# FFN gather path reworked: the residual add moves from VectorE into the indirect gather DMAs, with the 0.5 factor folded into the expert output copy

A Trainium2 kernel in raw Bass, reviewed for correctness before it was run.

## The reference

~~~python
import numpy as np
import jax
import jax.numpy as jnp
def _softmax(x, axis=-1):
    return jax.nn.softmax(x, axis=axis)
def _gelu(x):
    return jax.nn.gelu(x, approximate=True)
def _silu(x):
    return jax.nn.silu(x)
def _sigmoid(x):
    return jax.nn.sigmoid(x)
def _layernorm(x, axis=-1, eps=1e-05):
    m = jnp.mean(x, axis=axis, keepdims=True)
    v = jnp.var(x, axis=axis, keepdims=True)
    return (x - m) / jnp.sqrt(v + eps)
def _scatter_add(tgt, idx, src, axis=0):
    return tgt.at[idx].add(src)
def _segment_sum(src, seg, n):
    return jax.ops.segment_sum(src, seg, n)
kernel_name = 'mk_macaron_d1_jaxref_r4_98a085'
def setup_inputs(seed: int=0):
    np.random.seed(seed)
    _w = jnp.asarray
    def _L0_attn_setup():
        import jax, jax.numpy as jnp
        import numpy as np
        B, T = (4, 512)
        D_MODEL = 256
        N_HEADS = 8
        HEAD_DIM = 64
        KV_LRANK = 64
        def _orthogonalize_per_head(w):
            chunks = w.reshape(N_HEADS, HEAD_DIM, D_MODEL)
            def ns(m):
                A = m @ m.T
                Bm = 1.5 * jnp.eye(HEAD_DIM, dtype=m.dtype) - 0.5 * A
                return Bm @ m
            return jax.vmap(ns)(chunks).reshape(w.shape)
        key = jax.random.key(seed)
        ks = jax.random.split(key, 6)
        def lin(k, out_dim, in_dim):
            bound = 1.0 / np.sqrt(in_dim)
            return jax.random.uniform(k, (out_dim, in_dim), jnp.float32, -bound, bound)
        Wq = _orthogonalize_per_head(lin(ks[0], N_HEADS * HEAD_DIM, D_MODEL))
        return {'x': jax.random.normal(ks[1], (B, T, D_MODEL), jnp.float32), 'Wq': Wq, 'Wkv_down': lin(ks[2], KV_LRANK, D_MODEL), 'Wk_up': lin(ks[3], N_HEADS * HEAD_DIM, KV_LRANK), 'Wv_up': lin(ks[4], N_HEADS * HEAD_DIM, KV_LRANK), 'Wo': lin(ks[5], D_MODEL, N_HEADS * HEAD_DIM)}
    _L0_attn_in = _L0_attn_setup()
    def _L0_ffn_setup():
        import jax, jax.numpy as jnp
        import numpy as np
        B, S, H, I, E = (2, 1024, 256, 128, 8)
        key = jax.random.key(seed)
        ks = jax.random.split(key, 5)
        scale_h = 1.0 / np.sqrt(H)
        scale_i = 1.0 / np.sqrt(I)
        return {'hidden_states': jax.random.normal(ks[0], (B, S, H), dtype=jnp.float32), 'gate_w': jax.random.normal(ks[1], (E, H), dtype=jnp.float32) * scale_h, 'w_gate': jax.random.normal(ks[2], (E, I, H), dtype=jnp.float32) * scale_h, 'w_up': jax.random.normal(ks[3], (E, I, H), dtype=jnp.float32) * scale_h, 'w_down': jax.random.normal(ks[4], (E, H, I), dtype=jnp.float32) * scale_i}
    _L0_ffn_in = _L0_ffn_setup()
    _d = {'L0_attn_x': _L0_attn_in['x'], 'L0_attn_Wq': _L0_attn_in['Wq'], 'L0_attn_Wkv_down': _L0_attn_in['Wkv_down'], 'L0_attn_Wk_up': _L0_attn_in['Wk_up'], 'L0_attn_Wv_up': _L0_attn_in['Wv_up'], 'L0_attn_Wo': _L0_attn_in['Wo'], 'L0_ffn_gate_w': _L0_ffn_in['gate_w'], 'L0_ffn_w_gate': _L0_ffn_in['w_gate'], 'L0_ffn_w_up': _L0_ffn_in['w_up'], 'L0_ffn_w_down': _L0_ffn_in['w_down']}
    _x0 = _d['L0_attn_x']
    _d['L0_attn_x'] = jax.random.normal(jax.random.fold_in(jax.random.key(seed), 1), (4, 1024, 256), dtype=_x0.dtype)
    del _x0
    return _d
def reference(L0_attn_x, L0_attn_Wq, L0_attn_Wkv_down, L0_attn_Wk_up, L0_attn_Wv_up, L0_attn_Wo, L0_ffn_gate_w, L0_ffn_w_gate, L0_ffn_w_up, L0_ffn_w_down):
    def _L0_attn_ref(x, Wq, Wkv_down, Wk_up, Wv_up, Wo):
        import jax, jax.numpy as jnp
        import numpy as np
        B, T = (4, 512)
        D_MODEL = 256
        N_HEADS = 8
        HEAD_DIM = 64
        KV_LRANK = 64
        def _orthogonalize_per_head(w):
            chunks = w.reshape(N_HEADS, HEAD_DIM, D_MODEL)
            def ns(m):
                A = m @ m.T
                Bm = 1.5 * jnp.eye(HEAD_DIM, dtype=m.dtype) - 0.5 * A
                return Bm @ m
            return jax.vmap(ns)(chunks).reshape(w.shape)
        b, t, _ = x.shape
        q = (x @ Wq.T).reshape(b, t, N_HEADS, HEAD_DIM)
        kv_latent = x @ Wkv_down.T
        k = (kv_latent @ Wk_up.T).reshape(b, t, N_HEADS, HEAD_DIM)
        v = (kv_latent @ Wv_up.T).reshape(b, t, N_HEADS, HEAD_DIM)
        scale = HEAD_DIM ** (-0.5)
        scores = jnp.einsum('bqhd,bkhd->bhqk', q, k) * scale
        attn = jax.nn.softmax(scores, axis=-1)
        out = jnp.einsum('bhqk,bkhd->bqhd', attn, v)
        out = out.reshape(b, t, N_HEADS * HEAD_DIM)
        return out @ Wo.T
    def _L0_ffn_ref(hidden_states, gate_w, w_gate, w_up, w_down):
        import jax, jax.numpy as jnp
        import numpy as np
        B, S, H, I, E = (2, 1024, 256, 128, 8)
        b, s, h = hidden_states.shape
        x = hidden_states.reshape(-1, h)
        logits = x @ gate_w.T
        top_v = jnp.max(logits, axis=-1)
        sel = jnp.argmax(logits, axis=-1)
        rw = jax.nn.sigmoid(top_v)
        out = jnp.zeros_like(x)
        n_exp = gate_w.shape[0]
        for e in range(n_exp):
            mask = (sel == e).astype(x.dtype)
            xs = x * (rw * mask)[:, None]
            g = xs @ w_gate[e].T
            u = xs @ w_up[e].T
            out = out + u * jax.nn.silu(g) @ w_down[e].T
        return out.reshape(b, s, h)
    x = L0_attn_x
    x = x + 0.5 * _L0_ffn_ref(_layernorm(x, axis=-1), L0_ffn_gate_w, L0_ffn_w_gate, L0_ffn_w_up, L0_ffn_w_down)
    x = x + _L0_attn_ref(_layernorm(x, axis=-1), L0_attn_Wq, L0_attn_Wkv_down, L0_attn_Wk_up, L0_attn_Wv_up, L0_attn_Wo)
    x = x + 0.5 * _L0_ffn_ref(_layernorm(x, axis=-1), L0_ffn_gate_w, L0_ffn_w_gate, L0_ffn_w_up, L0_ffn_w_down)
    return x
_drawn_inputs = setup_inputs
def setup_inputs(seed=0):
    import zlib
    import numpy as np
    out = dict(_drawn_inputs(seed))
    spreads = {}
    factors = {'L0_attn_Wq': 3.989,
     'L0_attn_Wkv_down': 4.05,
     'L0_attn_Wk_up': 3.821,
     'L0_attn_Wv_up': 3.5,
     'L0_attn_Wo': 3.448}
    for name, (base, spread) in spreads.items():
        noise = np.random.default_rng([zlib.crc32(name.encode()), seed]).standard_normal(out[name].shape)
        drawn = base * np.exp(spread * noise) if base else spread * noise
        out[name] = jnp.asarray(drawn.astype(out[name].dtype))
    for name, factor in factors.items():
        out[name] = (out[name] * factor).astype(out[name].dtype)
    return out
~~~

## The kernel before

This version passed the check below.

Parts that the change does not touch are left out, as marked.

~~~python
from contextlib import ExitStack
import concourse.bass as bass
from concourse import mybir
from concourse.alu_op_type import AluOpType as ALU
ACT = mybir.ActivationFunctionType
F32 = mybir.dt.float32
BF16 = mybir.dt.bfloat16
F32R = mybir.dt.float32r
I32 = mybir.dt.int32
AX_X = mybir.AxisListType.X
ds = bass.ds
P = 128
D = 256
DC = D // P
BATCH = 4
SEQ = 1024
TOK = BATCH * SEQ
NT = TOK // P
HEADS = 8
HD = 64
PAIRS = HEADS // 2
EXPERTS = 8
INNER = 128
SLOT_TILES = NT + EXPERTS
SLOTS = SLOT_TILES * P
EPS = 1e-5
SCALE = HD ** -0.5
HALF = 512
QT = SEQ // P
KT = SEQ // P
STEPS = 2 * KT
BLOCKS = STEPS // 2
MAXES = QT * 2
LOADS = 4
LAG = 3
RING = 4
ROW_PAIRS = QT // 2
QUERY_BLOCKS = (3, 4)
ROUTER_BLOCKS = ((0, 7), (1, 0), (1, 7), (2, 0), (2, 3), (2, 4), (2, 7), (3, 0), (3, 3), (3, 4), (3, 6), (3, 7))
EARLY = len(ROUTER_BLOCKS)
MAX_PIECES = MAXES // BLOCKS
BACK = QT + ROW_PAIRS + 2
FOLD_O = (7, 4)
QUARTERS = HALF // P
PROBS = 2
def build(nc, x_in, gate_t, w_gu, w_dn, w_q, w_k, w_v, w_o_t, w_kvd, out):
    with ExitStack() as ctx:
        def sb(name, shape, dt=F32):
            return ctx.enter_context(nc.sbuf_tensor(name, shape, dt))
        sems = {}
        def sem(name):
            if name not in sems:
                sems[name] = ctx.enter_context(nc.semaphore(name))
            return sems[name]
        scaled_x = nc.dram_tensor("scaled_x", [TOK, D], F32, kind="Internal").ap()
        sorted_y = nc.dram_tensor("sorted_y", [SLOTS, D], F32, kind="Internal").ap()
# ... lines 57 to 122 left out
        ps = [ctx.enter_context(nc.psum_tensor(f"ps{i}", [P, 2, HALF], F32)) for i in range(3)]
        ps_o = ctx.enter_context(nc.psum_tensor("ps_o", [P, HALF], F32))
        ps_x = ctx.enter_context(nc.psum_tensor("ps_x", [P, HALF], F32))
# ... lines 126 to 130 left out
        out_tiles = out.rearrange("b (t p) d -> p (b t) d", p=P)
        def x_tile(t):
            return x_res[:, ds(t * D, D)] if not isinstance(t, int) else x_res[:, t * D:(t + 1) * D]
        def each(eng, n, body):
# ... lines 135 to 170 left out
        def act_transposed(act, tag):
            def body(i, first, between=None):
                for k in range(2):
                    n = 2 * i + k
# ... lines 175 to 177 left out
                    if not first:
                        act.wait_ge(sem(f"logit_{tag}"), n - 1)
                    nc.scalar.activation(x_col[:, k, :], banks[k], ACT.Copy).then_inc(sem(f"col_ready_{tag}"), 1)
            if tag == "f1":
                n = NT // LOADS // 4
# ... lines 183 to 218 left out
        def link(ins):
            link_count[0] += 1
            ins.then_inc(sem("dve_link"), 1)
            nc.vector.wait_ge(sem("dve_link"), link_count[0])
        def tile_stats(t, tag):
            nc.vector.bn_stats(stats[:, ds(t, 1), :], x_tile(t)).then_inc(sem(f"stats_{tag}"), 1)
        def dve_stats(dve, tag, t0, t1, part=0):
            dve_variance(dve, tag, t0, t1)
# ... lines 227 to 252 left out
        def dve_route(dve, tag):
# ... lines 254 to 272 left out
            nc.vector.tensor_tensor(st[:, 4, :], st[:, 4, :], st[:, 3, :], ALU.mult)
            nc.vector.tensor_tensor(st[:, 5, :], st[:, 5, :], st[:, 3, :], ALU.mult).then_inc(sem(f"scale_{tag}"), 1)
            dve.wait_ge(sem(f"ranks_{tag}"), 2)
            a, b = route_tmp(0), route_tmp(3)
# ... lines 277 to 333 left out
        def dve_tile_experts(dve, tag, ends):
# ... lines 335 to 348 left out
            for j in range(RING + LAG - 2, -1, -1):
                link(nc.vector.scalar_tensor_tensor(code, code, float(EXPERTS), digit(j), ALU.mult, ALU.add))
            nc.vector.tensor_copy(tile_experts[:, :], code).then_inc(sem(f"tile_expert_{tag}"), 1)
        def pe_tokens(pe, tag):
# ... lines 353 to 360 left out
        def act_hot_id(act, tag):
            act.wait_ge(sem(f"hot_hi_{tag}"), 1)
            nc.scalar.activation(hot_id[:, :, 1, :], hot_hi[:, :, :], ACT.Copy, scale=my_p[:, 0:1]) \
                .then_inc(sem(f"hot_id_{tag}"), 1)
        def pe_ranks(pe, tag):
# ... lines 366 to 371 left out
        def act_exp_top(act, tag):
            act.wait_ge(sem(f"top_{tag}"), 1)
            nc.scalar.activation(st[:, 3, :], st[:, 7, :], ACT.Exp, scale=-1.0).then_inc(sem(f"exp_top_{tag}"), 1)
        def act_scaled_rows(act, tag):
            act.wait_ge(sem(f"scale_{tag}"), 1)
            def body(i, first):
                for k in range(RING):
                    if not first:
                        act.wait_ge(sem(f"stored{k}_{tag}"), 16 * i)
                    for j in range(2):
                        t = 2 * (RING * i + k) + j
                        nc.scalar.activation(rows_store[:, k, j * D:(j + 1) * D], x_tile(t), ACT.Identity,
                                             bias=st[:, 5, ds(t, 1)], scale=st[:, 4, ds(t, 1)]) \
                            .then_inc(sem(f"scaled_{tag}"), 1)
            last = NT // (2 * RING) - 1
            body(0, True)
            with act.Fori(1, last) as i:
                body(i, False)
            act_hot_id(act, tag)
            body(last, False)
        def sp_scaled_rows(sp, tag):
            def body(i, first):
                for k in range(RING):
                    n = RING * i + k
                    row = n * 2 * P if first else sp.snap(n * 2 * P)
                    sp.wait_ge(sem(f"scaled_{tag}"), 2 * n + 2)
                    sp.dma_start(scaled_x[ds(row, 2 * P), :].rearrange("(j p) d -> p j d", j=2),
                                 rows_store[:, k, :].rearrange("p (j d) -> p j d", j=2)) \
                        .then_inc(sem(f"stored{k}_{tag}"), 16)
            body(0, True)
            with sp.Fori(1, NT // (2 * RING)) as i:
                body(i, False)
        def pool_sorted_rows(pool, tag):
# ... lines 405 to 407 left out
            for t in range(SLOT_TILES):
                k = t % RING
                if t >= RING:
                    pool.wait_ge(sem(f"in_turned_{tag}"), t - RING + 1)
                pool.indirect_dma_start(rows_in[:, k, :], None, scaled_x[:, :],
                                        bass.IndirectOffsetOnAxis(ap=token_of[:, t:t + 1], axis=0)) \
                    .then_inc(sem(f"in{k}_{tag}"), 16)
        def old(t, n):
# ... lines 416 to 418 left out
        def expert_tiles(eng, tile):
            for t in range(RING):
                tile(t, t % RING, False)
            with eng.Fori(0, (SLOT_TILES // RING - 2) // 2) as i:
                for h in range(2):
                    for k in range(RING):
# ... lines 425 to 427 left out
        def pe_experts(pe, tag):
            def turn(t, k):
                pe.wait_ge(sem(f"in{k}_{tag}"), 16 * (t // RING + 1) if isinstance(t, int) else (t - k) * 4 + 16)
                if old(t, 2):
                    pe.wait_ge(sem(f"rows_{tag}"), t - 1)
# ... lines 433 to 437 left out
            def load_experts(group):
                code = pe.value_load(tile_experts[0:1, ds(group, 1)], min_val=0, max_val=EXPERTS ** (RING + LAG) - 1)
                ready.append([code // EXPERTS ** j % EXPERTS for j in range(RING + LAG)])
            def gate_up(t, k, e):
# ... lines 442 to 444 left out
                for c in range(DC):
                    last = nc.tensor.matmul(banks[2 + k % 2][:, 0:2 * INNER], rows_t[:, k % 2, c * P:(c + 1) * P],
                                            gu_rows[:, ds(e * (DC * 2 * INNER) + c * 2 * INNER, 2 * INNER)],
                                            start=(c == 0), stop=(c == DC - 1))
                last.then_inc(sem(f"gate_up_{tag}"), 1)
            def turn_hidden(t, k):
                pe.wait_ge(sem(f"hid_{tag}"), t + 1)
                if old(t, 2):
                    pe.wait_ge(sem(f"hid_t_{tag}"), t - 1)
                nc.tensor.transpose(banks[4 + k % 2][:, 0:P], hid[:, k % 2, :], ident[:, :]) \
                    .then_inc(sem(f"hid_turned_{tag}"), 1)
            def down(t, k, e):
                pe.wait_ge(sem(f"hid_t_{tag}"), t + 1)
                if old(t, 2):
                    pe.wait_ge(sem(f"y_ready_{tag}"), t - 1)
                nc.tensor.matmul(banks[6 + k % 2][:, 0:D], hid_t[:, k % 2, :], dn_rows[:, ds(e * D, D)],
                                 start=True, stop=True).then_inc(sem(f"down_{tag}"), 1)
            def tile(t, k, ahead):
                if k == 0 and not ready:
                    load_experts(t // RING)
                if k == 0:
                    digits[:] = ready.pop()
                if in_range(t):
                    gate_up(t, k, digits[k + LAG])
                if in_range(t - LAG):
                    down(t - LAG, (k - LAG) % RING, digits[k])
                if k == 2 and ahead:
                    load_experts(t // RING + 1)
                if in_range(t + 2):
                    turn(t + 2, (k + 2) % RING)
                if in_range(t - 1):
                    turn_hidden(t - 1, (k - 1) % RING)
            pe.wait_ge(sem(f"experts_loaded_{tag}"), 32)
            pe.wait_ge(sem(f"tile_expert_{tag}"), 1)
            turn(0, 0)
            turn(1, 1)
            expert_tiles(pe, tile)
        def act_experts(act, tag):
            def y_out(t, k):
                act.wait_ge(sem(f"down_{tag}"), t + 1)
                if old(t, RING):
                    act.wait_ge(sem(f"y_stored{k}_{tag}"), 16 * (t // RING) if isinstance(t, int) else (t - k) * 4)
                nc.scalar.activation(y_rows[:, k, :], banks[6 + k % 2][:, 0:D], ACT.Copy) \
                    .then_inc(sem(f"y_ready_{tag}"), 1)
            def silu(t, k):
                act.wait_ge(sem(f"gate_up_{tag}"), t + 1)
                if old(t, 2):
                    act.wait_ge(sem(f"hid_{tag}"), t - 1)
                nc.scalar.activation(silu_g[:, k % 2, :], banks[2 + k % 2][:, 0:INNER], ACT.Silu) \
                    .then_inc(sem(f"silu_{tag}"), 1)
            def store(t, k):
                row = t * P if isinstance(t, int) else act.snap(t * P)
                act.wait_ge(sem(f"y_ready_{tag}"), t + 1)
                act.dma_start(sorted_y[ds(row, P), :], y_rows[:, k, :]).then_inc(sem(f"y_stored{k}_{tag}"), 16)
            def tile(t, k, ahead):
                if in_range(t):
                    silu(t, k)
                if in_range(t - LAG):
                    y_out(t - LAG, (k - LAG) % RING)
                if in_range(t - LAG - 1):
                    store(t - LAG - 1, (k - LAG - 1) % RING)
            expert_tiles(act, tile)
        def dve_experts(dve, tag):
            def copy_in(t, k):
                dve.wait_ge(sem(f"in_turned_{tag}"), t + 1)
                if old(t, 2):
                    dve.wait_ge(sem(f"gate_up_{tag}"), t - 1)
                nc.vector.tensor_copy(rows_t[:, k % 2, :], banks[k % 2][:, 0:D]).then_inc(sem(f"rows_{tag}"), 1)
            def copy_hidden(t, k):
                dve.wait_ge(sem(f"hid_turned_{tag}"), t + 1)
                if old(t, 2):
                    dve.wait_ge(sem(f"down_{tag}"), t - 1)
                nc.vector.tensor_copy(hid_t[:, k % 2, :], banks[4 + k % 2][:, 0:P]).then_inc(sem(f"hid_t_{tag}"), 1)
            def gated(t, k):
                dve.wait_ge(sem(f"silu_{tag}"), t + 1)
                if old(t, 2):
                    dve.wait_ge(sem(f"hid_turned_{tag}"), t - 1)
                nc.vector.tensor_tensor(hid[:, k % 2, :], silu_g[:, k % 2, :], banks[2 + k % 2][:, INNER:2 * INNER],
                                        ALU.mult).then_inc(sem(f"hid_{tag}"), 1)
            def tile(t, k, ahead):
                if in_range(t):
                    gated(t, k)
                if in_range(t + 2):
                    copy_in(t + 2, (k + 2) % RING)
                if in_range(t - 1):
                    copy_hidden(t - 1, (k - 1) % RING)
            copy_in(0, 0)
            copy_in(1, 1)
            expert_tiles(dve, tile)
        def pool_gather(pool, tag):
            for k in range(RING):
                pool.wait_ge(sem(f"y_stored{k}_{tag}"), 16 * (SLOT_TILES // RING))
            for t in range(NT):
                k = t % RING
                if t >= RING:
                    pool.wait_ge(sem(f"ffn_added_{tag}"), t - RING + 1)
                if tag == "f1" and t == NT // 2:
                    pool.memset(shift_row.bitcast(F32), 0.0).then_inc(sem("q_fill"), 1)
                    pool.memset(shift_ones.bitcast(F32), 0.0).then_inc(sem("q_fill"), 1)
                    pool.wait_ge(sem("q_fill"), 2)
                    for a in range(2):
                        pool.memset(shift_ones[a * HD:a * HD + 1, :].bitcast(F32), 1.0).then_inc(sem("q_fill"), 1)
                pool.indirect_dma_start(rows_back[:, k, :], None, sorted_y[:, :],
                                        bass.IndirectOffsetOnAxis(ap=slots[:, t:t + 1], axis=0)) \
                    .then_inc(sem(f"gathered{k}_{tag}"), 16)
        def dve_gathered(dve, tag, i, k):
            t = RING * i + k
            dve.wait_ge(sem(f"gathered{k}_{tag}"), 16 * i + 16)
            nc.vector.scalar_tensor_tensor(x_tile(t), rows_back[:, k, :], 0.5, x_tile(t),
                                           ALU.mult, ALU.add).then_inc(sem(f"ffn_added_{tag}"), 1)
            if tag == "f1":
                dve.wait_ge(sem(f"ffn_added_{tag}"), t + 1)
                tile_stats(t, "att")
        def dve_gather(dve):
            with dve.Fori(0, NT // RING) as i:
                for k in range(RING):
                    dve_gathered(dve, "f2", i, k)
            dve.wait_ge(sem("ffn_added_f2"), NT)
        def pe_queries(pe, slot, c, tokens, bank):
            for d in range(DC):
                last = nc.tensor.matmul(bank, w_qk[:, d, slot, :], xn_t[:, d, ds(tokens, HALF)],
                                        start=(d == 0), stop=(d == DC - 1))
            last.then_inc(sem("q_made"), 1)
        def act_queries(act, slot, c, n, bank):
            act.wait_ge(sem("q_made"), n + 1)
            nc.scalar.activation(q_hi[:, slot, c * HALF:(c + 1) * HALF], bank, ACT.Copy).then_inc(sem("q_hi"), 1)
        def dve_queries(dve, slot, c, n, bank):
            cols = slice(c * HALF, (c + 1) * HALF)
            dve.wait_ge(sem("q_hi"), n + 1)
            nc.vector.tensor_tensor(q_lo[:, slot, cols], bank, q_hi[:, slot, cols].bitcast(F32), ALU.subtract) \
                .then_inc(sem("q_lo"), 1)
        def pe_max(pe, slot, m, keys, n, first):
            qt, half = m // 2, m % 2
            if not first:
                pe.wait_ge(sem("max_taken"), n)
            for a, h in enumerate(head_rows):
                last = nc.tensor.matmul(ps_m[a], q_hi[h, slot, qt * P:(qt + 1) * P],
                                        keys[h, k_hi, half * HALF:(half + 1) * HALF], start=True, stop=True)
            last.then_inc(sem("max_scores"), 1)
        def dve_max(dve, m, n):
            dve.wait_ge(sem("max_scores"), n + 1)
            nc.vector.tensor_reduce(maxes[:, 2 * m:2 * m + 2], ps[2][:, :, :], AX_X, ALU.max) \
                .then_inc(sem("max_taken"), 1)
        def dve_shift(dve, n, u, c):
            dve.wait_ge(sem("max_taken"), n)
            cols = slice(c * QT, (c + 1) * QT)
            halves = maxes[:, c * MAXES:(c + 1) * MAXES].rearrange("p (q h a) -> p a q h", h=2, a=2)
            nc.vector.tensor_tensor(top_q[:, cols].rearrange("p (a q) -> p a q", a=2), halves[:, :, :, 0],
                                    halves[:, :, :, 1], ALU.max).then_inc(sem("shift_top"), 1)
            dve.wait_ge(sem("shift_top"), u + 1)
            if not isinstance(u, int) or u > 0:
                dve.wait_ge(sem("shift_turned"), u)
            nc.vector.tensor_scalar(shift_q[:, cols].bitcast(F32R), top_q[:, cols], -1.0, None, ALU.mult) \
                .then_inc(sem("shift_made"), 1)
        def pe_shift(pe, u, c):
            pe.wait_ge(sem("shift_made"), u + 1)
            nc.tensor.transpose(ps_x[0:QT, 0:P], shift_q[:, c * QT:(c + 1) * QT], ident[:, :]) \
                .then_inc(sem("shift_turned"), 1)
        def act_shift(act, u, c):
            act.wait_ge(sem("shift_turned"), u + 1)
            nc.scalar.activation(shift_t[:, c, :], ps_x[0:QT, 0:P], ACT.Copy).then_inc(sem("shift_copied"), 1)
        def sp_shift(sp, u, c):
            sp.wait_ge(sem("shift_copied"), u + 1)
# ... lines 608 to 611 left out
        def dve_norm_rows(dve, nb, i):
# ... lines 613 to 615 left out
            for j in range(2):
                t = QT * nb + 2 * i + j
                nc.vector.tensor_scalar(row_pairs[:, i % 2, j * D:(j + 1) * D], x_tile(t), st[:, 4, ds(t, 1)],
                                        st[:, 5, ds(t, 1)], ALU.mult, ALU.add).then_inc(sem("rows_ready"), 1)
        def act_norm_rows(act, nb, i):
            act.wait_ge(sem("rows_turned"), ROW_PAIRS * nb + i - 1)
            for j in range(2):
                t = QT * nb + 2 * i + j
                nc.scalar.activation(row_pairs[:, i % 2, j * D:(j + 1) * D], x_tile(t), ACT.Identity,
                                     bias=st[:, 5, ds(t, 1)], scale=st[:, 4, ds(t, 1)]).then_inc(sem("rows_ready"), 1)
        def pe_turn_rows(pe, nb, i, bank):
            n = ROW_PAIRS * nb + i
# ... lines 628 to 632 left out
        def act_columns(act, nb, i, bank):
            act.wait_ge(sem("rows_turned"), ROW_PAIRS * nb + i + 1)
            nc.scalar.activation(
                xn_t[:, :, ds(nb * SEQ + i * 2 * P, 2 * P)].rearrange("p c (j n) -> p c j n", j=2),
                bank.rearrange("p (j c n) -> p c j n", j=2, c=DC), ACT.Copy).then_inc(sem("columns_ready"), 1)
        def pe_latents(pe, nb, j, bank):
            for d in range(DC):
                last = nc.tensor.matmul(bank, kvd[:, d, :], xn_t[:, d, ds(nb * SEQ + j * HALF, HALF)],
                                        start=(d == 0), stop=(d == DC - 1))
            last.then_inc(sem("lat_made"), 1)
        def act_latents(act, nb, j, bank):
            act.wait_ge(sem("lat_made"), 2 * nb + j + 1)
            nc.scalar.activation(row_pairs[:, j, :], bank, ACT.Copy).then_inc(sem("lat_f"), 1)
            nc.scalar.activation(keys_next[:, 0, j * HALF:(j + 1) * HALF], bank, ACT.Copy).then_inc(sem("lat_hi"), 1)
        def dve_keys_lo(dve, nb, j, bank):
            cols = slice(j * HALF, (j + 1) * HALF)
# ... lines 649 to 662 left out
        def act_early_rows(act, n):
# ... lines 664 to 666 left out
            for j in range(2):
                t = 2 * n + j
                nc.scalar.activation(x_row[:, n % 2, j * D:(j + 1) * D], x_tile(t), ACT.Identity,
                                     bias=st[:, 5, t:t + 1], scale=st[:, 4, t:t + 1]).then_inc(sem("row_ready_f2"), 1)
        def pe_early_turn(pe, n):
            pe.wait_ge(sem("row_ready_f2"), 2 * n + 2)
# ... lines 673 to 677 left out
        def act_early_columns(act, n):
            act.wait_ge(sem("row_turned_f2"), n + 1)
            if n >= 2:
                act.wait_ge(sem("logit_f2"), n - 1)
            nc.scalar.activation(x_col[:, n % 2, :], ps_x[:, :], ACT.Copy).then_inc(sem("col_ready_f2"), 1)
        def pe_early_logits(pe, n):
            pe.wait_ge(sem("col_ready_f2"), n + 1)
# ... lines 685 to 694 left out
        def router_pair(p, d):
            return ROUTER_BLOCKS.index((p, d)) if (p, d) in ROUTER_BLOCKS else None
        STEP_B = PAIRS * STEPS
        SUM_B = PAIRS * 2 * (KT - 1)
        NORM_B = PAIRS * 2 - 1 + QUARTERS
# ... lines 700 to 880 left out
        def act_attention(act):
# ... lines 882 to 891 left out
            def batch(b):
# ... lines 893 to 897 left out
                def exps(p, s):
# ... lines 899 to 912 left out
                    dst = prob_sum[:, c, :, :] if kt == 0 else probs[kt % PROBS]
                    nc.scalar.activation(dst, ps_s[n % 2][:, :, :], ACT.Exp, scale=SCALE).then_inc(sem("exp_done"), 1)
                def copy_o(p, c):
                    act.wait_ge(sem("valued"), STEP_B * b + p * STEPS + (c + 1) * KT)
                    nc.scalar.activation(att_o[:, p, c * HALF:(c + 1) * HALF], ps_o[:, :], ACT.Copy) \
                        .then_inc(sem("o_copied"), 1)
                def copy_denominators(p, c):
                    act.wait_ge(sem("denoms"), 2 * PAIRS * b + 2 * p + c + 1)
                    if p:
                        act.wait_ge(sem("normed"), NORM_B * b + 2 * (p - 1) + c + 1)
                    nc.scalar.activation(denom[:, c, :], ps_x[:, :], ACT.Copy).then_inc(sem("den_copied"), 1)
                def before_values(p, d):
                    if not last_batch and p == 0 and d == 0:
# ... lines 926 to 977 left out
        def dve_attention(dve):
            def gathered(t):
                dve_gathered(dve, "f1", t // RING, t % RING)
            for t in range(QT):
# ... lines 982 to 986 left out
            for j in range(2):
                dve_keys_lo(dve, 0, j, banks[4 + j])
                gathered(QT + ROW_PAIRS + j)
            for j in range(2):
                dve_latent_rows(dve, 0, j, banks[4 + j])
# ... lines 992 to 995 left out
            for m in range(MAXES):
# ... lines 997 to 1001 left out
                for t in range(BACK + m * (NT - BACK) // MAXES, BACK + (m + 1) * (NT - BACK) // MAXES):
                    gathered(t)
            dve_stats(dve, "att", QT, NT, 1)
            def batch(b):
                last_batch = isinstance(b, int)
# ... lines 1007 to 1017 left out
                def normalize(p, c, first, n):
                    dve.wait_ge(sem("o_copied"), 2 * PAIRS * b + 2 * p + c + 1)
                    o = att_o[:, p, c * HALF + first:c * HALF + first + n]
                    nc.vector.tensor_tensor(o, o, denom[:, c, first:first + n], ALU.mult).then_inc(sem("normed"), 1)
                def norm_part(p, d):
                    if d == 1 and p:
                        normalize(p - 1, 0, 0, HALF)
                    if d in (2, 3) and p:
                        invert(p - 1, 1, (d - 2) * HALF // 2, HALF // 2, 4 * p if d == 3 else 0)
                    if d == 4 and p:
                        normalize(p - 1, 1, 0, HALF)
                    if d in (6, 7):
                        invert(p, 0, (d - 6) * HALF // 2, HALF // 2, 4 * p + 2 if d == 7 else 0)
                for p in range(PAIRS):
                    g = PAIRS * b + p
                    for d in range(BLOCKS):
                        todo = list(range(d * MAX_PIECES, (d + 1) * MAX_PIECES)) if max_next(p) else []
                        def pieces(n):
                            for m in todo[:n]:
# ... lines 1037 to 1042 left out
                        if last_batch and p == 0 and d == 0:
                            dve_variance(dve, "f2", 0, 2 * EARLY)
                        if last_batch and p == 0 and d == 1:
                            dve_scale(dve, "f2", 0, 2 * EARLY, 0)
                        if not last_batch and p in (1, 2) and d == 1:
                            dve_latent_rows(dve, b + 1, p - 1, ps_x[:, :])
                        norm_part(p, d)
                        if last_batch and router_pair(p, d) is not None:
                            dve_keep_logits(dve, router_pair(p, d))
                        pieces(1)
# ... lines 1053 to 1058 left out
                def add_projected(t):
                    dve.wait_ge(sem("projected"), QT * b + t + 1)
                    x = x_res[:, ds((b * QT + t) * D, D)]
                    nc.vector.tensor_tensor(x, x, ps_m[t % 2][:, 0:D], ALU.add).then_inc(sem("att_added"), 1)
                    dve.wait_ge(sem("att_added"), QT * b + t + 1)
                    tile_stats(b * QT + t, "f2")
                normalize(PAIRS - 1, 0, 0, HALF)
                for t in range(QT):
# ... lines 1067 to 1070 left out
                    add_projected(t)
            with dve.Fori(0, BATCH - 1) as b:
                batch(b)
            batch(BATCH - 1)
            dve.wait_ge(sem("att_added"), NT)
        def pool_attention(pool):
            def batch(b):
                for p in range(PAIRS):
                    for c in range(2):
                        for kt in range(1, KT):
# ... lines 1081 to 1083 left out
                            if kt == 1:
                                pool.wait_ge(sem("valued"), STEP_B * b + n)
                            else:
                                pool.wait_ge(sem("summed"), SUM_B * b + k * (KT - 1) + kt - 1)
                            t = prob_sum[:, c, :, :].rearrange("p a n -> p (a n)")
                            nc.gpsimd.tensor_tensor(t, t, probs[kt % PROBS].rearrange("p a n -> p (a n)"), ALU.add) \
                                .then_inc(sem("summed"), 1)
            with pool.Fori(0, BATCH - 1) as b:
                batch(b)
            batch(BATCH - 1)
        def sp_attention(sp):
            def batch():
                for src, dst in ((keys_next, keys_now), (latent_next, latent_now)):
                    sp.dma_start(dst[:, :, :].bitcast(F32), src[:, :, :].bitcast(F32)).then_inc(sem("batch_ready"), 16)
            sp.wait_ge(sem("lat_rows"), 2)
            batch()
            sp.wait_ge(sem("q_fill"), 4)
            sp_shift(sp, 0, 0)
            def pairs(b, last_batch):
                for p in range(PAIRS):
                    u = 2 * (PAIRS * b + p)
                    sp_shift(sp, u + 1, 1)
                    if not last_batch or p < PAIRS - 1:
                        sp_shift(sp, u + 2, 0)
            with sp.Fori(0, BATCH - 1) as b:
                pairs(b, False)
                sp.wait_ge(sem("valued"), STEP_B * b + STEP_B)
                batch()
            pairs(BATCH - 1, True)
            sp.wait_ge(sem("batch_ready"), 32 * BATCH)
            for c in range(2):
                sp.wait_ge(sem(f"shift_placed{c}"), 32 * BATCH * PAIRS)
        @block.sync
        def _(sp):
            for g in range(LOADS):
                n = NT // LOADS
                sp.dma_start(x_res[:, g * n * D:(g + 1) * n * D].rearrange("p (t d) -> p t d", d=D),
                             x_tiles[:, g * n:(g + 1) * n, :]).then_inc(sem(f"x_loaded{g}"), 16)
            sp.dma_start(gu_sb, w_gu).then_inc(sem("experts_loaded_f1"), 16)
            sp.dma_start(dn_sb, w_dn).then_inc(sem("experts_loaded_f1"), 16)
            sp_scaled_rows(sp, "f1")
            sp_attention(sp)
            sp_scaled_rows(sp, "f2")
            with sp.Fori(0, NT) as t:
                col = sp.snap(t * D)
                sp.wait_ge(sem("ffn_added_f2"), t + 1)
                sp.dma_start(out_tiles[:, ds(t, 1), :], x_res[:, ds(col, D)].unsqueeze(1)) \
                    .then_inc(sem("out_stored"), 16)
            sp.wait_ge(sem("out_stored"), 16 * NT)
        @block.gpsimd
        def _(pool):
            def mask(dst, compare, name, fill, base):
                pool.affine_select(out=base, in_=base, pattern=[[-1, P]], compare_op=compare, fill=fill,
                                   base=0, channel_multiplier=1).then_inc(sem(name), 1)
            pool.memset(ones[:, :], 1.0).then_inc(sem("filled"), 1)
            pool.memset(ident[:, :], 0.0).then_inc(sem("filled"), 1)
            pool.memset(before[:, :], 0.0).then_inc(sem("filled"), 1)
            pool.wait_ge(sem("filled"), 3)
            mask(ident, ALU.not_equal, "masks", 1.0, ident[:, :])
            mask(before, ALU.is_ge, "masks", 1.0, before[:, :])
            pool.iota(small[:, 7, :], [[-1, EXPERTS]], base=EXPERTS, channel_multiplier=0,
                      allow_small_or_imprecise_dtypes=True).then_inc(sem("masks"), 1)
            for table, pattern, slope in ((count_p, [[1, P]], 0), (row0, [[P, SLOT_TILES]], 0), (my_p, [[0, 1]], 1)):
                pool.iota(table[:, :], pattern, base=0, channel_multiplier=slope,
                          allow_small_or_imprecise_dtypes=True).then_inc(sem("tables"), 1)
            pool_sorted_rows(pool, "f1")
            pool_gather(pool, "f1")
            pool_attention(pool)
            pool.wait_ge(sem("valued"), STEP_B * BATCH)
            pool_sorted_rows(pool, "f2")
            pool_gather(pool, "f2")
        @block.vector
        def _(dve):
            for tag in ("f1", "f2"):
                dve_rows(dve, tag)
                if tag == "f1":
                    dve.wait_ge(sem("masks"), 3)
                    dve.wait_ge(sem("tables"), 3)
                ends = dve_route(dve, tag)
                dve_tile_experts(dve, tag, ends)
                dve_experts(dve, tag)
                if tag == "f1":
                    dve_attention(dve)
                else:
                    dve_gather(dve)
        @block.scalar
        def _(act):
            act.dma_start(gate_w[:, :, :], gate_t).then_inc(sem("consts_loaded"), 16)
            for half in range(2):
                act.dma_start(kvd[:, :, half * HD:(half + 1) * HD], w_kvd).then_inc(sem("consts_loaded"), 16)
            for dst, src in ((q_raw, w_q), (k_raw, w_k), (v_raw, w_v), (o_raw, w_o_t)):
                act.dma_start(dst, src).then_inc(sem("raw_loaded"), 16)
            act_std(act, "f1", 0, NT // LOADS)
            act_transposed(act, "f1")
            act_exp_top(act, "f1")
            act_scaled_rows(act, "f1")
            act_experts(act, "f1")
            for p in range(PAIRS):
                for a in range(2):
                    act.wait_ge(sem("folded"), 4 * p + 2 * a + 1)
                    nc.scalar.activation(w_qk[:, :, p, a * HD:(a + 1) * HD],
                                         banks[5 + a].rearrange("p (c n) -> p c n", c=DC)[:, :, 0:HD], ACT.Copy) \
                        .then_inc(sem("fold_copied"), 1)
                    act.wait_ge(sem("folded"), 4 * p + 2 * a + 2)
                    nc.scalar.activation(w_vo[a * HD:(a + 1) * HD, p, :], banks[FOLD_O[a]][a * HD:(a + 1) * HD, 0:D],
                                         ACT.Copy) \
                        .then_inc(sem("fold_copied"), 1)
            act_attention(act)
            act_std(act, "f2", 2 * EARLY, NT, 1)
            act_transposed(act, "f2")
            act_exp_top(act, "f2")
            act_scaled_rows(act, "f2")
            act_experts(act, "f2")
        @block.tensor
        def _(pe):
            pe.wait_ge(sem("consts_loaded"), 48)
            pe.wait_ge(sem("masks"), 3)
            pe_transposed(pe, "f1")
            pe_ranks(pe, "f1")
            pe_tokens(pe, "f1")
            pe_experts(pe, "f1")
            pe.wait_ge(sem("y_ready_f1"), SLOT_TILES)
            pe.wait_ge(sem("raw_loaded"), 64)
            for p in range(PAIRS):
# ... lines 1208 to 1218 left out
            pe_attention(pe)
            pe_transposed(pe, "f2")
            pe_ranks(pe, "f2")
            pe_tokens(pe, "f2")
            pe_experts(pe, "f2")
_OUT = ((BATCH, SEQ, D), "float32")
def kernel(L0_attn_x, L0_attn_Wq, L0_attn_Wkv_down, L0_attn_Wk_up, L0_attn_Wv_up, L0_attn_Wo,
           L0_ffn_gate_w, L0_ffn_w_gate, L0_ffn_w_up, L0_ffn_w_down):
    import numpy as np
    import concourse.bacc as bacc
    from concourse.bass_utils import run_bass_kernel_spmd
    def rows(w):
        w = np.asarray(w)
        return w.reshape(-1, P, w.shape[-1]).transpose(1, 0, 2)
    gu = np.concatenate([np.asarray(L0_ffn_w_gate), np.asarray(L0_ffn_w_up)], axis=1)
    arrays = {
        "x_in": np.asarray(L0_attn_x),
# ... lines 1236 to 1246 left out
    args = [nc.dram_tensor(name, a.shape, F32, kind="ExternalInput").ap() for name, a in arrays.items()]
    out = nc.dram_tensor("out", _OUT[0], F32, kind="ExternalOutput").ap()
# ... lines 1249 to 1252 left out
~~~

## The change

The expert rows are halved where ScalarE copies them out of PSUM, so each gathered row can be added to the residual unchanged. The Pool gather then accumulates straight into `x_res` with `compute_op=ALU.add`. This removes the `rows_back` ring, one VectorE pass per tile and the Pool's wait for that pass. VectorE keeps only the statistics for the attention norm, and after the second FFN the store queue follows the gathers directly.

~~~diff
--- before.py
+++ after.py
@@ -483,9 +483,9 @@
             def y_out(t, k):
                 act.wait_ge(sem(f"down_{tag}"), t + 1)
                 if old(t, RING):
                     act.wait_ge(sem(f"y_stored{k}_{tag}"), 16 * (t // RING) if isinstance(t, int) else (t - k) * 4)
-                nc.scalar.activation(y_rows[:, k, :], banks[6 + k % 2][:, 0:D], ACT.Copy) \
+                nc.scalar.activation(y_rows[:, k, :], banks[6 + k % 2][:, 0:D], ACT.Copy, scale=0.5) \
                     .then_inc(sem(f"y_ready_{tag}"), 1)
             def silu(t, k):
                 act.wait_ge(sem(f"gate_up_{tag}"), t + 1)
                 if old(t, 2):
@@ -535,32 +535,21 @@
             for k in range(RING):
                 pool.wait_ge(sem(f"y_stored{k}_{tag}"), 16 * (SLOT_TILES // RING))
             for t in range(NT):
                 k = t % RING
-                if t >= RING:
-                    pool.wait_ge(sem(f"ffn_added_{tag}"), t - RING + 1)
                 if tag == "f1" and t == NT // 2:
                     pool.memset(shift_row.bitcast(F32), 0.0).then_inc(sem("q_fill"), 1)
                     pool.memset(shift_ones.bitcast(F32), 0.0).then_inc(sem("q_fill"), 1)
                     pool.wait_ge(sem("q_fill"), 2)
                     for a in range(2):
                         pool.memset(shift_ones[a * HD:a * HD + 1, :].bitcast(F32), 1.0).then_inc(sem("q_fill"), 1)
-                pool.indirect_dma_start(rows_back[:, k, :], None, sorted_y[:, :],
-                                        bass.IndirectOffsetOnAxis(ap=slots[:, t:t + 1], axis=0)) \
-                    .then_inc(sem(f"gathered{k}_{tag}"), 16)
+                pool.indirect_dma_start(x_tile(t), None, sorted_y[:, :],
+                                        bass.IndirectOffsetOnAxis(ap=slots[:, t:t + 1], axis=0),
+                                        compute_op=ALU.add).then_inc(sem(f"gathered{k}_{tag}"), 16)
         def dve_gathered(dve, tag, i, k):
             t = RING * i + k
             dve.wait_ge(sem(f"gathered{k}_{tag}"), 16 * i + 16)
-            nc.vector.scalar_tensor_tensor(x_tile(t), rows_back[:, k, :], 0.5, x_tile(t),
-                                           ALU.mult, ALU.add).then_inc(sem(f"ffn_added_{tag}"), 1)
-            if tag == "f1":
-                dve.wait_ge(sem(f"ffn_added_{tag}"), t + 1)
-                tile_stats(t, "att")
-        def dve_gather(dve):
-            with dve.Fori(0, NT // RING) as i:
-                for k in range(RING):
-                    dve_gathered(dve, "f2", i, k)
-            dve.wait_ge(sem("ffn_added_f2"), NT)
+            tile_stats(t, "att")
         def pe_queries(pe, slot, c, tokens, bank):
             for d in range(DC):
                 last = nc.tensor.matmul(bank, w_qk[:, d, slot, :], xn_t[:, d, ds(tokens, HALF)],
                                         start=(d == 0), stop=(d == DC - 1))
@@ -1123,13 +1112,11 @@
             sp.dma_start(dn_sb, w_dn).then_inc(sem("experts_loaded_f1"), 16)
             sp_scaled_rows(sp, "f1")
             sp_attention(sp)
             sp_scaled_rows(sp, "f2")
-            with sp.Fori(0, NT) as t:
-                col = sp.snap(t * D)
-                sp.wait_ge(sem("ffn_added_f2"), t + 1)
-                sp.dma_start(out_tiles[:, ds(t, 1), :], x_res[:, ds(col, D)].unsqueeze(1)) \
-                    .then_inc(sem("out_stored"), 16)
+            for t in range(NT):
+                sp.wait_ge(sem(f"gathered{t % RING}_f2"), 16 * (t // RING) + 16)
+                sp.dma_start(out_tiles[:, t:t + 1, :], x_tile(t).unsqueeze(1)).then_inc(sem("out_stored"), 16)
             sp.wait_ge(sem("out_stored"), 16 * NT)
         @block.gpsimd
         def _(pool):
             def mask(dst, compare, name, fill, base):
@@ -1163,10 +1150,8 @@
                 dve_tile_experts(dve, tag, ends)
                 dve_experts(dve, tag)
                 if tag == "f1":
                     dve_attention(dve)
-                else:
-                    dve_gather(dve)
         @block.scalar
         def _(act):
             act.dma_start(gate_w[:, :, :], gate_t).then_inc(sem("consts_loaded"), 16)
             for half in range(2):
~~~

## The check

The check is the build for the chip, then a run in the instruction-level simulator with its race detector on. The run must end, and the outputs must be finite and agree with the reference within bounds. The ways it can end:

A. it passes
B. a data race: two accesses to the same memory (SBUF, PSUM or DRAM) that nothing orders, a PSUM bank conflict among them
C. a semaphore race: a wait that different increments can meet, or an increment or clear that is not ordered with a wait and can change what the wait sees
D. deadlock or hang: instructions wait on each other for ever, whether the build finds the cycle, the simulator stops, or the run times out
E. NaN or inf turns up in an output or on the way
F. wrong values: finite, but they differ from the reference by more than the check allows
G. a read of memory that was never written or still holds another tile's data, or an access out of bounds
H. the build refuses the kernel: no space, an operand or instruction that the hardware rules do not allow, or a check of the builder such as low-precision accumulation
I. the chip stops the program with an error

## The review, before the run

**Semaphores `gathered{k}_{tag}`: the place that deserves the least trust.** There are four per FFN, with `k = t % RING`, and each serves eight DMAs (NT = 32, RING = 4).

Before the change, the gather for tile t waited for `ffn_added_{tag}` to reach `t - RING + 1`. VectorE raises that count only after its own wait on tile t-4's gather. So tile t-4 had landed, and its wait had passed, before the next increment source on that semaphore was issued. At most one DMA per semaphore was in flight.

That wait is now deleted and nothing replaces it. Pool waits for `y_stored{k}` once and then issues all 32 accumulates, stopping only for `q_fill` at t = 16. Tiles 0, 4, 8, … 28 can all be in flight on `gathered0_f1`.

VectorE's wait for tile 0 is `dve.wait_ge(sem(f"gathered{k}_{tag}"), 16 * i + 16)`, that is, 16. Each DMA raises the semaphore through 16 engines that finish independently. Ten increments from tile 0 and six from tile 4 also make 16, and `bn_stats` would then read a partly accumulated `x_tile(0)`. The Trainium skill's DMA page describes this case and asks for one semaphore per in-flight slot. Issuing from one queue does not order the completions.

The second FFN has the same shape. SP waits for `16 * (t // RING) + 16` and then stores `x_tile(t)`, while later gathers share the count. Only the last wait on each semaphore, 128, needs every increment.

The rest of the kernel avoids this situation. `in{k}`, `stored{k}` and `y_stored{k}` each have a wait before reuse, the initial loads use `x_loaded{g}`, and `out_stored` is waited on only at its total.

**Memsets of `shift_row` and `shift_ones`.** At t = 16 the old wait needed `ffn_added_f1 >= 13`, so tile 12 had been added. VectorE adds tile 12 after `dve_keys_lo(dve, 0, 0, …)`, hence probably after the weight folds. That ordering is gone too. If these views share memory with the raw weights or another earlier buffer, the memsets now race. The allocation is not shown, so this stays open. It would arise later than the first gather wait.

**`x_res` itself.** The accumulate reads and writes `x_tile(t)`. Earlier reads by `act_scaled_rows` are ordered through `scaled`, `stored`, the row gathers, the experts and `y_stored`. Writes by `add_projected` precede the second FFN's statistics and scaling. Tiles are disjoint, and each is accumulated once per FFN. No new conflict appears, provided the `gathered` waits mean what they say.

**`sorted_y`.** Pool waits for all four `y_stored` totals, 16 × 10 each for 40 slot tiles. The second FFN's stores come after VectorE has consumed every first-FFN gather. Safe under the same proviso.

**Counts and hangs.** Each `gathered{k}` reaches 8 × 16 = 128, and the last wait asks for 16 × 7 + 16 = 128. `out_stored` reaches 16 × 32, as waited. Every shown use of `ffn_added` is removed, so no shown wait is left without a producer. VectorE simply finishes after `dve_experts` for f2.

**Statistics.** `tile_stats` is still called for all 32 tiles under `att`, and only the first FFN reaches `dve_gathered`.

**Operands.** The accumulate is issued from GpSimd, the engine that supports it. Both sides are F32 with 256 columns. `x_tile(t)` gets an integer t in the unrolled loops, and `unsqueeze(1)` matches the `[P, 1, D]` destination.

**Numerics.** `scale=0.5` on an F32 copy is exact barring underflow, and both FFNs use that factor. The sum is still x + 0.5y.

**Initialisation.** `x_res` is fully loaded before either accumulate, and the source rows are written first.

A: 0.15, B: 0.11, C: 0.64, D: 0.02, E: 0.01, F: 0.02, G: 0.01, H: 0.03, I: 0.01

Forecast: C

## The result

The version failed with a semaphore race.

~~~text
SemaphoreRace: DVE (I-2002) waits for semaphore $140 gathered0_f1 >= 16, which can be met by Pool (I-549) (incremented it to 16) and also by Pool (I-585) (incremented it to 64): on hardware the wait may pass after either.
~~~

## The repair

A later version passed the same check. Against the failing version:

~~~diff
--- before.py
+++ after.py
@@ -538,22 +538,22 @@
                 k = t % RING
                 if tag == "f1" and t == NT // 2:
                     pool.memset(shift_row.bitcast(F32), 0.0).then_inc(sem("q_fill"), 1)
                     pool.memset(shift_ones.bitcast(F32), 0.0).then_inc(sem("q_fill"), 1)
                     pool.wait_ge(sem("q_fill"), 2)
                     for a in range(2):
                         pool.memset(shift_ones[a * HD:a * HD + 1, :].bitcast(F32), 1.0).then_inc(sem("q_fill"), 1)
                 pool.indirect_dma_start(x_tile(t), None, sorted_y[:, :],
                                         bass.IndirectOffsetOnAxis(ap=slots[:, t:t + 1], axis=0),
-                                        compute_op=ALU.add).then_inc(sem(f"gathered{k}_{tag}"), 16)
+                                        compute_op=ALU.add).then_inc(sem(f"gathered{t // RING}_{tag}"), 16)
         def dve_gathered(dve, tag, i, k):
             t = RING * i + k
-            dve.wait_ge(sem(f"gathered{k}_{tag}"), 16 * i + 16)
+            dve.wait_ge(sem(f"gathered{i}_{tag}"), 16 * RING)
             tile_stats(t, "att")
         def pe_queries(pe, slot, c, tokens, bank):
             for d in range(DC):
                 last = nc.tensor.matmul(bank, w_qk[:, d, slot, :], xn_t[:, d, ds(tokens, HALF)],
                                         start=(d == 0), stop=(d == DC - 1))
             last.then_inc(sem("q_made"), 1)
         def act_queries(act, slot, c, n, bank):
             act.wait_ge(sem("q_made"), n + 1)
             nc.scalar.activation(q_hi[:, slot, c * HALF:(c + 1) * HALF], bank, ACT.Copy).then_inc(sem("q_hi"), 1)
@@ -1107,22 +1107,24 @@
             for g in range(LOADS):
                 n = NT // LOADS
                 sp.dma_start(x_res[:, g * n * D:(g + 1) * n * D].rearrange("p (t d) -> p t d", d=D),
                              x_tiles[:, g * n:(g + 1) * n, :]).then_inc(sem(f"x_loaded{g}"), 16)
             sp.dma_start(gu_sb, w_gu).then_inc(sem("experts_loaded_f1"), 16)
             sp.dma_start(dn_sb, w_dn).then_inc(sem("experts_loaded_f1"), 16)
             sp_scaled_rows(sp, "f1")
             sp_attention(sp)
             sp_scaled_rows(sp, "f2")
-            for t in range(NT):
-                sp.wait_ge(sem(f"gathered{t % RING}_f2"), 16 * (t // RING) + 16)
-                sp.dma_start(out_tiles[:, t:t + 1, :], x_tile(t).unsqueeze(1)).then_inc(sem("out_stored"), 16)
-            sp.wait_ge(sem("out_stored"), 16 * NT)
+            for g in range(NT // RING):
+                sp.wait_ge(sem(f"gathered{g}_f2"), 16 * RING)
+                sp.dma_start(out_tiles[:, g * RING:(g + 1) * RING, :],
+                             x_res[:, g * RING * D:(g + 1) * RING * D].rearrange("p (t d) -> p t d", d=D)) \
+                    .then_inc(sem("out_stored"), 16)
+            sp.wait_ge(sem("out_stored"), 16 * NT // RING)
         @block.gpsimd
         def _(pool):
             def mask(dst, compare, name, fill, base):
                 pool.affine_select(out=base, in_=base, pattern=[[-1, P]], compare_op=compare, fill=fill,
                                    base=0, channel_multiplier=1).then_inc(sem(name), 1)
             pool.memset(ones[:, :], 1.0).then_inc(sem("filled"), 1)
             pool.memset(ident[:, :], 0.0).then_inc(sem("filled"), 1)
             pool.memset(before[:, :], 0.0).then_inc(sem("filled"), 1)
             pool.wait_ge(sem("filled"), 3)
~~~

## Which parts matter

Each of these was run through the same check:

- only the part of the repair at lines 547 to 550 (from `compute_op=ALU.add).then_inc(sem(f"gathered{k}_{tag}"), 16)`) of the failing version: failed with a semaphore race ("SemaphoreRace: SP (I-302) waits for semaphore $122 gathered0_f2 >= 16, which can be met by Pool (I-1387) (incremented it to 16) and also by Pool (I-1396) (incremented it to 64): on hardware the wait may pass after either.")
- only the part of the repair at lines 1116 to 1119 (from `for t in range(NT):`) of the failing version: failed with a semaphore race, as before

## Why

**The fault.** Each semaphore `gathered{k}_{tag}`, with `k = t % RING`, collects eight gather DMAs per FFN. With NT = 32 and RING = 4, `gathered0_f1` is raised by tiles 0, 4, 8, … 28, from 16 up to 128. The consumer waits for partial counts: `dve.wait_ge(sem(f"gathered{k}_{tag}"), 16 * i + 16)`.

A partial count identifies one DMA only if the next DMA on that semaphore is not issued until the counted ones have landed. The earlier version ensured that with `pool.wait_ge(sem(f"ffn_added_{tag}"), t - RING + 1)`. Before issuing tile t, Pool needed VectorE to have added tile t-4, and VectorE did so only after its own wait on tile t-4's gather. The change deletes that wait because the `rows_back` ring is gone, but the wait also kept the semaphore count unambiguous. Nothing replaces it.

**The message.** VectorE's wait for `gathered0_f1 >= 16` is tile 0's wait. The increment to 16 is the first DMA on that semaphore, tile 0. The increment to 64 is the fourth, tile 12 (16, 32, 48, 64). Pool may have issued both before VectorE's wait passes, so the 16 can be made up of increments from several DMAs. The same reasoning makes tiles 4 and 8 candidates. Why the tool names the increment to 64 and not the one to 32 is not settled by what is shown.

**The second site.** SP had the same fault in the second FFN: `sp.wait_ge(sem(f"gathered{t % RING}_f2"), 16 * (t // RING) + 16)`.

**The repair.** Pool now raises `gathered{t // RING}_{tag}`, so each of eight semaphores per FFN collects four consecutive tiles and ends at 64. VectorE and SP both wait for `16 * RING` = 64, the full total. No proper subset of the increments makes 64, so the wait can pass only when all four DMAs have landed. This cures the race, and it restores no wait on Pool. The cost is that the first tile of a group waits for the fourth.

**What the partial runs decide.**
- Only the Pool and VectorE lines: the reported failure moves to SP, `gathered0_f2 >= 16`. With the new grouping, 16 and 64 there are tiles 0 and 3. SP's old count is again a partial one. By count it would also be unreachable later: tile 16 asks for 80 on a semaphore that ends at 64. The run reported the race and shows no hang.
- Only the SP lines: a semaphore race, as before. VectorE's partial wait is untouched.

Both parts are therefore needed: Pool's increment and each consumer's wait must use the same grouping and the full total.

**Lines not needed for the cure.** Merging four output stores into one DMA is not what removes the race. Thirty-two per-tile stores behind `gathered{t // RING}_f2 >= 16 * RING` should do as well (not run). The final wait changes to `16 * NT // RING` = 128 only because there are now eight stores. `scale=0.5`, the accumulate into `x_tile(t)` and the memsets at `t == NT // 2` are unchanged in the version that passed.

## On a chip

It can do harm on a chip: the Trainium skill's page "DMA: Bandwidth & Descriptors" says the 16 engines of a DMA finish independently, and it reports stale partitions on trn2 when two in-flight DMAs shared a semaphore. Here `bn_stats` could read an `x_res` tile before its add is complete, and in the second FFN SP could store such a tile to the output. That rests on the skill page and the code; no chip run is shown.

## The review in hindsight

The review was right. The deciding step was asking what else the deleted `ffn_added` wait did: "At most one DMA per semaphore was in flight", followed by "That wait is now deleted and nothing replaces it."

It then took the first wait, 16, and showed with numbers that increments from two DMAs can satisfy it. It also found the SP site, which the partial run later exposed. Its example used tiles 0 and 4, while the tool named the fourth DMA, tile 12; the mechanism is the same.

The open question about the `shift_row` and `shift_ones` memsets is answered by the repaired version: it keeps those lines without the deleted wait, and it passed. No real flaw in the argument.

## What to carry to other kernels

When a change removes a buffer ring and the wait that protected it, check whether that wait also kept each DMA semaphore to one transfer in flight. For every wait on a DMA semaphore, list all DMAs that may be issued before that wait passes. A wait below their combined total can be met by a mixture of increments, unless each later DMA is issued only after the counted ones have landed. Give each group its own semaphore and wait for the group's full total, and change the producer and every consumer together; here either half alone still failed.
